# A change to a kernel

A Trainium2 kernel in Tile. Each change is traced through the code before it is run; then its result is given, and at the end why.

## The reference

~~~python
import numpy as np
import jax
import jax.numpy as jnp
def _softmax(x, axis=-1):
    return jax.nn.softmax(x, axis=axis)
def _gelu(x):
    return jax.nn.gelu(x, approximate=True)
def _silu(x):
    return jax.nn.silu(x)
def _sigmoid(x):
    return jax.nn.sigmoid(x)
def _layernorm(x, axis=-1, eps=1e-5):
    m = jnp.mean(x, axis=axis, keepdims=True)
    v = jnp.var(x, axis=axis, keepdims=True)
    return (x - m) / jnp.sqrt(v + eps)
def _scatter_add(tgt, idx, src, axis=0):
    return tgt.at[idx].add(src)
def _segment_sum(src, seg, n):
    return jax.ops.segment_sum(src, seg, n)
kernel_name = 'mk_rec_standalone_d1_rec_d1349f'
def setup_inputs(seed: int = 0):
    np.random.seed(seed)
    _w = jnp.asarray
    def _rec_inputs():
        import jax
        import jax.numpy as jnp
        _rk = jax.random.key(seed)
        r_inputs = 7.22013e-05 + 1.00017 * jax.random.normal(jax.random.fold_in(_rk, 1), (1024, 32, 128), jnp.float32)
        return r_inputs
    r_inputs = _rec_inputs()
    def _L0_rec_setup():
        import jax, jax.numpy as jnp
        import numpy as np
        import itertools
        FIELD_SIZE = 32
        EMBED_SIZE = 128
        _pairs = np.array(list(itertools.combinations(range(FIELD_SIZE), 2)), dtype=np.int32)
        I_IDX = jnp.asarray(_pairs[:, 0])
        J_IDX = jnp.asarray(_pairs[:, 1])
        key = jax.random.key(seed)
        k1, k2 = jax.random.split(key)
        B = 2048
        P = FIELD_SIZE * (FIELD_SIZE - 1) // 2
        inputs = jax.random.normal(k1, (B, FIELD_SIZE, EMBED_SIZE), dtype=jnp.float32)
        W = jax.random.normal(k2, (P, EMBED_SIZE, EMBED_SIZE), dtype=jnp.float32) * (1.0 / np.sqrt(EMBED_SIZE))
        return {'inputs': inputs, 'W': W}
    _L0_rec_all = _L0_rec_setup()
    _L0_rec_in = {k: v for k, v in _L0_rec_all.items() if k in ('W', )}
    del _L0_rec_all
    return {
        "r_inputs": r_inputs,
        "L0_rec_W": _L0_rec_in["W"],
    }
def reference(r_inputs, L0_rec_W):
    import jax
    import jax.numpy as jnp
    def _L0_rec_ref(inputs, W):
        import jax, jax.numpy as jnp
        import numpy as np
        import itertools
        FIELD_SIZE = 32
        EMBED_SIZE = 128
        _pairs = np.array(list(itertools.combinations(range(FIELD_SIZE), 2)), dtype=np.int32)
        I_IDX = jnp.asarray(_pairs[:, 0])
        J_IDX = jnp.asarray(_pairs[:, 1])
        v_i = inputs[:, I_IDX, :]
        v_j = inputs[:, J_IDX, :]
        transformed = jnp.einsum('bpd,ped->bpe', v_i, W)
        return transformed * v_j
    y = _L0_rec_ref(r_inputs, L0_rec_W)
    return y
~~~

## The kernel

This version passes the check below.

~~~python
from contextlib import ExitStack
import concourse.bass as bass
import concourse.tile as tile
from concourse import mybir
from concourse._compat import with_exitstack
F32 = mybir.dt.float32
F32R = mybir.dt.float32r
ALU = mybir.AluOpType
P = 128
NF = 32
NQ = NF * (NF - 1) // 2
BT = 1024
HB = 512
WC = 2
WL = 8
OG = 4
EPS = 2.0**-12
NATIVE = 5
SHARED = 16
XDLAG = 10
LAG = 3
WB = 3
WLEAD = 12
XAFTER = 54
XLEAD = 5
XG = 4
NE = 14
ROWS = 8 * NE
WAPART = tuple(range(12, 62, 2))
BACK = 3
XAT = (313, 219, 141, 52)
OWAIT = 20
SLAG = 2
def _pairs():
    return [(i, j) for i in range(NF - 2, -1, -1) for j in range(i + 1, NF)]
@with_exitstack
def kernel_body(
    ctx: ExitStack,
    tc: tile.TileContext,
    xt: bass.AP,
    wt: bass.AP,
    out: bass.AP,
):
    nc = tc.nc
    pairs = _pairs()
    nchunk = NQ // WC
    xpool = ctx.enter_context(tc.tile_pool(name="x", bufs=1))
    spool = ctx.enter_context(tc.tile_pool(name="xs", bufs=2))
    rpool = ctx.enter_context(tc.tile_pool(name="wr", bufs=WB))
    wpool = ctx.enter_context(tc.tile_pool(name="ws", bufs=4))
    opool = ctx.enter_context(tc.tile_pool(name="o", bufs=1))
    ppool = ctx.enter_context(tc.tile_pool(name="ps", bufs=8, space=bass.MemoryType.PSUM))
    x_sb = {}
    def load_x(f, pieces=1, eng=None):
        if f == 0:
            t = rpool.tile([P, WL, P], F32, tag="w", name="x_0").rearrange("p q e -> p (q e)")
        else:
            t = xpool.tile([P, BT], F32, tag=f"x{f}", name=f"x_{f}")
        s = BT // pieces
        for k in range(pieces):
            (eng or nc.sync).dma_start(out=t[:, k * s : (k + 1) * s], in_=xt[f, :, k * s : (k + 1) * s])
        x_sb[f] = t
    w_raw = {}
    mark = xpool.tile([32, 16], F32, tag="mark", name="mark")
    def move_on(k):
        nc.gpsimd.dma_start(out=mark[: 2 * k], in_=xt[0, : 2 * k, :16].rearrange("(b a) n -> a b n", a=k))
    def load_apart(dst, src):
        nc.gpsimd.dma_start(out=dst[:ROWS], in_=src[:ROWS].rearrange("(b a) m n -> a b m n", a=NE))
        nc.sync.dma_start(out=dst[ROWS:], in_=src[ROWS:])
    def load_group(k):
        t = xpool.tile([P, XG, BT], F32, tag=f"g{k}", name=f"x_g{k}")
        f = XG * k + 1
        nc.sync.dma_start(out=t, in_=xt[f : f + XG].rearrange("m d b -> (m d b)").rearrange("(d m b) -> d m b", m=XG, b=BT))
        for m in range(XG):
            x_sb[f + m] = t[:, m, :]
    def load_w(c, splits=(0, WL), eng=nc.sync):
        w_raw[c] = rpool.tile([P, WL, P], F32, tag="w", name=f"w_{c}")
        if c in WAPART:
            load_apart(w_raw[c], wt[c])
            return
        for a, b in zip(splits, splits[1:]):
            eng.dma_start(out=w_raw[c][:, a:b, :], in_=wt[c, :, a:b, :])
    w_s = {}
    def split_w(c, u):
        k = c * WC % WL
        raw = w_raw[c * WC // WL][:, k : k + WC, :].rearrange("p q e -> p (q e)")
        h, l, d = [wpool.tile([P, WC * P], F32R, tag=t, name=f"{t}_{c}") for t in ("wh", "wl", "wd")]
        nc.scalar.mul(h, raw, 1.0 - 2.0**-13)
        nc.gpsimd.tensor_tensor(l, raw, h.bitcast(F32), ALU.subtract)
        nc.gpsimd.tensor_scalar(d, h.bitcast(F32), EPS, 1.0, ALU.mult, ALU.mult)
        nc.gpsimd.tensor_tensor(d, l.bitcast(F32), d.bitcast(F32), ALU.subtract)
        w_s[c] = (h, l, d)
    x_s = {}
    later = []
    def split_x(f, a, u):
        if a == 0:
            x_s[f] = [spool.tile([P, BT], F32R, tag=t, name=f"{t}_{f}") for t in ("xh", "xl", "xd")]
        s = slice(a, a + HB)
        h, l, d = [t[:, s] for t in x_s[f]]
        nc.scalar.mul(h, x_sb[f][:, s], 1.0 - 2.0**-13)
        nc.gpsimd.tensor_tensor(l, x_sb[f][:, s], h.bitcast(F32), ALU.subtract)
        nc.gpsimd.tensor_scalar(l, l.bitcast(F32), 1.0 / EPS, 1.0, ALU.mult, ALU.mult)
        if f > NF - 2 - NATIVE - SHARED:
            later.append((min(u + XDLAG, 2 * first_q[f] + LAG - 1), d, h.bitcast(F32), l.bitcast(F32)))
        else:
            nc.gpsimd.tensor_tensor(d, h.bitcast(F32), l.bitcast(F32), ALU.subtract)
    nq0 = NATIVE * (NATIVE + 1) // 2
    c0 = nq0 // WC
    first_q = {i: q for q, (i, j) in reversed(list(enumerate(pairs)))}
    todo = []
    for c in range(c0, nchunk):
        todo.append(((c - 3) * WC + 1, max(c * WC, nq0), lambda u, c=c: split_w(c, u)))
    for i in range(NF - 2 - NATIVE, -1, -1):
        for a in range(0, BT, HB):
            todo.append((first_q[i + 1] + 1 if i < NF - 3 - NATIVE else 2, first_q[i], lambda u, i=i, a=a: split_x(i, a, u)))
    todo.sort(key=lambda t: t[1])
    load_w(0, (0, 1, WL), nc.sync)
    load_x(NF - 2, pieces=2, eng=nc.scalar)
    load_x(NF - 1, pieces=2, eng=nc.scalar)
    load_x(NF - 3)
    load_x(NF - 4)
    load_w(1, eng=nc.sync)
    for f in range(NF - 5, NF - 4 - XLEAD, -1):
        load_x(f)
    load_w(2, eng=nc.sync)
    w_at = {}
    for c in range(WB, -(-NQ // WL)):
        free = (c - WB + 1) * WL if (c - WB) * WL < nq0 else 0
        early = 0 if XAFTER < c <= XAFTER + WB else WLEAD - 6
        w_at[max(c * WL - 3 * WC - 5 - early, free)] = c
    x_at = XAFTER * WL - 11
    assert x_at not in w_at and len(w_at) == NQ // WL - WB
    w_q = {c: q for q, c in w_at.items()}
    back = []
    ngroup = NF // XG // 2
    group_at = {q: k for k, q in enumerate(XAT)}
    assert all(q < first_q[XG * k + XG + 1] for q, k in group_at.items())
    until = {f"g{k}": q - OWAIT for q, k in group_at.items()}
    used = {t: n - 9 for n, t in enumerate(("s0", "s1", "s2", *sorted(until, reverse=True)))}
    def out_tile(g):
        t = min((t for t in used if (g + 1) * OG <= until.get(t, NQ + OG)), key=used.get)
        used[t] = g
        pool = xpool if t in until else opool
        return pool.tile([P, OG, BT], F32, tag=t, name=f"ot_{g}")
    ctx.enter_context(tc.manual_schedule())
    po, ots, stores = {}, {}, []
    def first(u):
        q, h = divmod(u, 2)
        i, c = pairs[q][0], q // WC
        r = slice(q % WC * P, (q % WC + 1) * P)
        s = slice(h * HB, (h + 1) * HB)
        po[u] = ppool.tile([P, HB], F32, tag="po", name=f"po_{u}")
        if q < nq0:
            nc.tensor.matmul(po[u], w_raw[q // WL][:, q % WL, :], x_sb[i][:, s], start=True, stop=True)
        else:
            for t in (0, 1):
                nc.tensor.matmul(po[u], w_s[c][t][:, r], x_s[i][t][:, s], start=t == 0, stop=t == 1)
            nc.scalar.mul(po[u], po[u], 1.0 + EPS)
    def second(u):
        q, h = divmod(u, 2)
        i, j = pairs[q]
        r = slice(q % WC * P, (q % WC + 1) * P)
        s = slice(h * HB, (h + 1) * HB)
        if q >= nq0:
            nc.tensor.matmul(
                po[u], w_s[q // WC][2][:, r], x_s[i][2][:, s], start=False, stop=True, skip_group_check=True
            )
        g, k = divmod(q, OG)
        if k == 0 and h == 0:
            ots[g] = out_tile(g)
        nc.vector.tensor_tensor(ots[g][:, k, s], po.pop(u), x_sb[j][:, s], ALU.mult)
        if q >= NQ - 2:
            stores.append((u + SLAG, out[g, :, k, s], ots[g][:, k, s]))
        elif g == 0 or q >= NQ - OG:
            if h == 1:
                stores.append((u + SLAG, out[g, :, k], ots[g][:, k]))
        elif k == OG - 1 and h == 1:
            stores.append((u + SLAG, out[g], ots[g]))
    for u in range(2 * NQ + LAG + SLAG):
        q = u // 2
        if u < 2 * NQ:
            i, j = pairs[q]
            if u % 2 == 0 and j == i + 1 and XG * ngroup < i - 2 - XLEAD:
                load_x(i - 2 - XLEAD)
            first(u)
            if u == 2 * nq0:
                move_on(5)
            if u % 2 == 0 and q in group_at:
                load_group(group_at[q])
            if u % 2 == 1 and q in w_at:
                load_w(w_at[q])
                if w_at[q] in WAPART:
                    back.append(q + BACK)
            if u % 2 == 0 and q in back:
                move_on(16 - NE if q < w_q[WAPART[-1]] else 13)
            if u == 2 * x_at + 1:
                load_x(0)
        if LAG <= u < 2 * NQ + LAG:
            second(u - LAG)
        while stores and stores[0][0] <= u - LAG:
            nc.scalar.dma_start(*stores.pop(0)[1:])
        if u % 2 == 1:
            ready = [t for t in todo if t[0] <= q]
            if ready:
                ready[0][2](u)
                todo.remove(ready[0])
        while later and later[0][0] <= u:
            nc.vector.tensor_tensor(*later.pop(0)[1:], ALU.subtract)
    assert not todo and not later and not stores
def kernel(**inputs):
    import numpy as _np
    import concourse.bacc as _bacc
    from concourse.bass_utils import run_bass_kernel_spmd as _run
    perm = _np.array([i * (2 * NF - 1 - i) // 2 + j - i - 1 for i, j in _pairs()])
    x = _np.asarray(inputs["r_inputs"])
    w = _np.asarray(inputs["L0_rec_W"])
    xt = _np.ascontiguousarray(x.transpose(1, 2, 0))
    for f in range(1, XG * 4, XG):
        xt[f : f + XG] = xt[f : f + XG].transpose(1, 0, 2).copy().reshape(XG, P, BT)
    wt = _np.ascontiguousarray(w[perm].reshape(NQ // WL, WL, P, P).transpose(0, 3, 1, 2))
    for c in WAPART:
        wt[c, :ROWS] = wt[c, :ROWS].reshape(NE, 8, WL, P).transpose(1, 0, 2, 3).reshape(ROWS, WL, P).copy()
    nc = _bacc.Bacc("TRN2", target_bir_lowering=False, num_devices=1, dynamic_dma_scratch_size=2048)
    arrays, args = {}, []
    for name, a in (("xt", xt), ("wt", wt)):
        arrays[f"in_{name}_dram"] = a
        args.append(nc.dram_tensor(f"in_{name}_dram", a.shape, mybir.dt.from_np(a.dtype), kind="ExternalInput").ap())
    args.append(nc.dram_tensor("out_0_dram", (-(-NQ // OG), P, OG, BT), F32, kind="ExternalOutput").ap())
    with tile.TileContext(nc) as tc:
        kernel_body(tc, *args)
    r = _run(nc, [arrays], core_ids=[0])
    got = r.results[0]["out_0_dram"]
    y = _np.empty((BT, NQ, P), _np.float32)
    y[:, perm, :] = got.transpose(3, 0, 2, 1).reshape(BT, -1, P)[:, :NQ]
    return y
~~~

## The check

Each version is built for the chip and then run in the instruction-level simulator with its race detector on. The run must end, and the outputs must be finite and agree with the reference within bounds. A version can fail by a data race, a semaphore race, a deadlock, NaN or inf, wrong values, a read of memory that it has not written, or a refusal by the build. The simulator fills memory that was never written with NaN and refuses most reads of bytes that still belong to an earlier tile. Tile gives a tile its slot at its first write; tiles of one tag take their slots in the order in which the code first writes them, while other ready work may be reordered; a deadlock over slots is found when the kernel is built.

## Change 1, to the kernel above

~~~diff
--- before.py
+++ after.py
@@ -21,6 +21,7 @@
 LAG = 3
 WB = 3
 WLEAD = 12
+WSOON = 4
 XAFTER = 54
 XLEAD = 5
 XG = 4
@@ -127,6 +128,8 @@
     for c in range(WB, -(-NQ // WL)):
         free = (c - WB + 1) * WL if (c - WB) * WL < nq0 else 0
         early = 0 if XAFTER < c <= XAFTER + WB else WLEAD - 6
+        if c in WAPART:
+            early += WSOON
         w_at[max(c * WL - 3 * WC - 5 - early, free)] = c
     x_at = XAFTER * WL - 11
     assert x_at not in w_at and len(w_at) == NQ // WL - WB
~~~

### Trace

1. The diff, in order.
   - `WSOON = 4` is a new constant.
   - In the `w_at` loop, `if c in WAPART: early += WSOON` moves the load of each even block c = 12..60 four q earlier. It touches `w_at`, hence `w_q`, `back`, the emission place of `load_w(c)`, and the order of first writes under tag "w" (`bufs=WB`, 3 slots, shared with `x_0`). No shape or operand changes.

2. New load places. The expression is `c * WL - 3 * WC - 5 - early`, that is 8c-11-early.
   - Odd c keep early 6 and 8c-17, except 55 and 57, which have early 0: 429 and 445.
   - Even c from 12 have early 10 and 8c-21: c=12 at 75, c=30 at 219, c=54 at 411, c=58 at 443, c=60 at 459.
   - c=56 has early 0+4: 448-15 = 433, formerly 437.
   - `free` exceeds 0 only for c=3 and 4, which are not in WAPART.

3. Do the asserts hold? `x_at` = 54·8-11 = 421. 8c-21 and 8c-17 are 3 and 7 mod 8, while 421 is 5 mod 8. Block 55 (429) and block 57 (445) are also 5 mod 8 but differ from 421. 433 is 1 mod 8 and stands alone. No keys collide, so `len(w_at)` stays 59. Both asserts hold.

4. Is the old tile of the slot read out before the new load is emitted? While the tiles are read out in the order of their first writes, block c takes the slot of the third tile before it. Normally that is block c-3, whose last chunk is C = 4c-9.
   - The todo entry `((c - 3) * WC + 1, ...)` makes `split_w(C)` ready at q = 2C-5 = 8c-23. The load stands at 8c-21.
   - Within one odd u, `load_w(w_at[q])` comes before `ready[0][2](u)`, so the split must be emitted by q = 8c-22.

5. Can `split_x` delay that split? One todo entry is emitted per q, earliest deadline first.
   - Near c=12, chunk 39 is ready at 73 with deadline 78. The row starting at 78 has its two `split_x` ready at 67. Chunk 36 (deadline 72) goes at 67, `split_x` at 68, chunk 37 at 69, the second `split_x` at 70. Chunk 39 then goes at 73, before the load at 75.
   - Middle trip c=30: chunk 111 at 217, load at 219.
   - Later rows are longer, so each split goes at its ready q, with even q left for `split_x`. The ordinary early loads close with two q in hand.

6. The stretch near `x_0` needs its own count, since `x_0` takes one place in tag "w". First writes in order: w_53, w_54 (411), x_0 (421), w_55 (429), w_56 (433).
   - x_0 takes w_52's slot: chunk 211 is split at 417, before 421.
   - w_55 takes w_53's slot: chunk 215 at 425, before 429.
   - w_56 needs one of the slots of w_54, x_0 and w_55. w_54's last chunk is 219, ready at (219-3)·2+1 = 433.

7. At q = 433, u = 867, `load_w(56)` is emitted first and `split_w(219)` at the end of the same u at the earliest. Could another slot be free? `split_x(0)` has ready time `first_q[1] + 1` = 436, so x_0 is still unread. w_55 covers q 440..447, and its first chunk 220 is ready only at 435. All three slots are held.

8. Who waits on whom? Block 56 is in WAPART, so `load_apart` issues `nc.gpsimd.dma_start(out=dst[:ROWS], ...)`. That first write waits until w_54 is released, which needs all its readers. One reader is `nc.gpsimd.tensor_tensor(l, raw, h.bitcast(F32), ALU.subtract)` of chunk 219, emitted later on the same GpSimd queue. The Trainium skill on DMA says a semaphore wait is made by the issuing sequencer before dispatch. The later subtract cannot pass it, so the wait never ends. Before the change the load stood at 437, after the split at 433.

9. Could reordering save it? `tc.manual_schedule()` is entered before the main loop. Its body is not printed; its name suggests that emission order is kept. A scheduler free to hoist the split would break the cycle.

10. Remaining place: w_58 (443) now precedes w_57 (445). By then `split_x(0)` is done (about 436 to 438) and chunk 223 of w_55 at 441, so both would find slots. `w_raw` is keyed by c, so the swap harms no index.

11. Weighing: the only fault found is met at block 56, where a GpSimd DMA waits for a slot whose release needs a later GpSimd instruction. This does not depend on timing if emission order is kept. The expected result is a slot deadlock, found when the kernel is built.

Verdict before the run: it deadlocks (chance of passing: 6 in 100).

### Result

The version deadlocked.

~~~text
DeadlockException: Deadlock detected!
Tile w_56_7363 (needed by I-7365, InstDMACopy from kernel.py::70) is waiting for a slot of tag 'w' of pool 'wr' (bufs=3); all of that tag's slots are held by w_54_7004, w_55_7297, x_0_7167.
If the tiles on a line above must be live at the same time, raise bufs= for their tag or give some of them another tag.
  line 232, in kernel: with tile.TileContext(nc) as tc:
~~~

## Trying a fix

Steps 6 to 8 already found this fault. w_56 is first written at q 433, while w_54, x_0 and w_55 hold all three slots of tag 'w'. A repair must keep block 56 at 437, behind chunk 219's split at 433, because `early` was 0 there on purpose.

~~~diff
--- before.py
+++ after.py
@@ -129,5 +129,5 @@
         free = (c - WB + 1) * WL if (c - WB) * WL < nq0 else 0
         early = 0 if XAFTER < c <= XAFTER + WB else WLEAD - 6
-        if c in WAPART:
+        if c in WAPART and early:
             early += WSOON
         w_at[max(c * WL - 3 * WC - 5 - early, free)] = c
~~~

Block 56 returns to 437, a free key, after w_54's last split at 433. The swapped pair then finds slots: x_0 is split by 438 and chunk 223 by 441, before w_58 at 443 and w_57 at 445. Chunk 227 at 449 precedes w_59 at 455, and chunk 231 at 457 precedes w_60 at 459. The remaining risk is a race among the earlier DMAs that the build failure hid; no printed line points to one. Chance of passing: 84 in 100.

The patched version passed the check.

The pass confirms the deadlock is gone and, with it, step 10's places for w_58 and w_57; the patched version was not run on a chip. The patch cures the fault, giving up only block 56's early load, one of 25; no other WAPART block lies in 55 to 57.

"A repair must keep block 56 at 437" is too strong: it needs only to stand behind the split, which q = 434 also does.

## Why change 1 failed

Tile gives a slot at the first write, and the load of block 56 has a DMA on the GpSimd queue, where each holder's last split also has a subtract that reads it. So one holder's last subtract must be emitted before that DMA; within one trip, `load_w(w_at[q])` stands ahead of `ready[0][2](u)`. This follows from the slot rule in the check, from `load_apart` and `split_w`, and from the loop body, given that `manual_schedule` keeps the emitted order on the GpSimd queue. Before the change, the zero `early` of blocks 55 to 57 protected these lines: block 56 was loaded four q behind the split.

On a chip. The build stops while the instructions are being ordered, so no program exists and nothing reaches a chip.

The trace in hindsight. Steps 6 to 8 decided it, and their order of first writes holds. The instruction that the message names differs from step 8's: counted in the changed file, `kernel.py::70` is the second DMA of `load_apart`, `nc.sync.dma_start(out=dst[ROWS:], in_=src[ROWS:])`. The GpSimd DMA one line above writes the same tile and needs the same slot, and it is the one that stands ahead of the subtracts on their queue.

Step 9 rested on the unprinted body of `manual_schedule`; the result settles that the split was not hoisted past the load. Step 8 named only w_54's reader as the blocked one, while step 7 covered the other two holders.

Step 10's pass over w_58 and w_57 was not reached by the failing build. The patched version keeps that swap and passed, so it found slots there.

To carry over. When loads into a small rotating tag are moved earlier, recount each load whose offset is special, and each stretch where another tile borrows a slot: for at least one held tile, no reader may stand behind the load on a queue that the load holds up, directly or through another wait. Emitting the last reader before the load ensures this, and order within one trip counts.
